# Hand-shake on the extra one-hot buffer between PE and DVE, plus a clean-up of build arguments, unused helpers and semaphore declarations

A Trainium2 kernel in raw Bass, reviewed for correctness before it was run.

## The reference

~~~python
import numpy as np
import jax
import jax.numpy as jnp
def _softmax(x, axis=-1):
    return jax.nn.softmax(x, axis=axis)
def _gelu(x):
    return jax.nn.gelu(x, approximate=True)
def _silu(x):
    return jax.nn.silu(x)
def _sigmoid(x):
    return jax.nn.sigmoid(x)
def _layernorm(x, axis=-1, eps=1e-05):
    m = jnp.mean(x, axis=axis, keepdims=True)
    v = jnp.var(x, axis=axis, keepdims=True)
    return (x - m) / jnp.sqrt(v + eps)
def _scatter_add(tgt, idx, src, axis=0):
    return tgt.at[idx].add(src)
def _segment_sum(src, seg, n):
    return jax.ops.segment_sum(src, seg, n)
kernel_name = 'mk_gnn_resnorm_d1_gnn_r8_8e77fd'
def setup_inputs(seed: int=0):
    np.random.seed(seed)
    _w = jnp.asarray
    def _rec_inputs():
        import jax
        import jax.numpy as jnp
        _gk = jax.random.key(seed)
        x = -0.000202 + 1 * jax.random.normal(jax.random.fold_in(_gk, 1), (12500, 128), jnp.float32)
        _s = jax.random.randint(jax.random.fold_in(_gk, 2), (200000,), 0, 12500, jnp.int32)
        _d = jax.random.randint(jax.random.fold_in(_gk, 3), (200000,), 0, 12500, jnp.int32)
        _loop = jnp.arange(12500, dtype=jnp.int32)
        src = jnp.concatenate([_s, _d, _loop])
        dst = jnp.concatenate([_d, _s, _loop])
        _o = jnp.argsort(dst, stable=True)
        src = src[_o]
        dst = dst[_o]
        edge_attr_64 = -5.3897e-05 + 0.999841 * jax.random.normal(jax.random.fold_in(_gk, 11), (412500, 64), jnp.float32)
        return (x, src, dst, edge_attr_64)
    x, src, dst, edge_attr_64 = _rec_inputs()
    def _L0_gnn_setup():
        import jax, jax.numpy as jnp
        import numpy as np
        N, E, D, DE, H = (6250, 50000, 128, 64, 8)
        EPS = 1e-05
        SLOPE = 0.2
        key = jax.random.key(seed)
        ks = jax.random.split(key, 16)
        def lin(k, fan_in, fan_out):
            return (jax.random.normal(k, (fan_in, fan_out), jnp.float32) / np.sqrt(fan_in)).astype(jnp.float32)
        return {'node_features': jax.random.normal(ks[0], (N, D), jnp.float32), 'edge_features': jax.random.normal(ks[1], (E, DE), jnp.float32), 'Wn': lin(ks[2], D, D), 'bn': jnp.zeros((D,), jnp.float32), 'Wq': lin(ks[3], D, D), 'bq': jnp.zeros((D,), jnp.float32), 'Wk': lin(ks[4], D, D), 'bk': jnp.zeros((D,), jnp.float32), 'Wv': lin(ks[5], D, D), 'bv': jnp.zeros((D,), jnp.float32), 'We': lin(ks[6], DE, D), 'be': jnp.zeros((D,), jnp.float32), 'A1': lin(ks[7], 3 * D, D), 'b1': jnp.zeros((D,), jnp.float32), 'A2': lin(ks[8], D, H), 'b2': jnp.zeros((H,), jnp.float32), 'gamma': jnp.ones((D,), jnp.float32), 'beta': jnp.zeros((D,), jnp.float32), 'edge_index': jax.random.randint(ks[9], (2, E), 0, N, dtype=jnp.int32)}
    _L0_gnn_all = _L0_gnn_setup()
    _L0_gnn_in = {k: v for k, v in _L0_gnn_all.items() if k in ('Wn', 'bn', 'Wq', 'bq', 'Wk', 'bk', 'Wv', 'bv', 'We', 'be', 'A1', 'b1', 'A2', 'b2', 'gamma', 'beta')}
    del _L0_gnn_all
    return {'x': x, 'src': src, 'dst': dst, 'edge_attr_64': edge_attr_64, 'L0_gnn_Wn': _L0_gnn_in['Wn'], 'L0_gnn_bn': _L0_gnn_in['bn'], 'L0_gnn_Wq': _L0_gnn_in['Wq'], 'L0_gnn_bq': _L0_gnn_in['bq'], 'L0_gnn_Wk': _L0_gnn_in['Wk'], 'L0_gnn_bk': _L0_gnn_in['bk'], 'L0_gnn_Wv': _L0_gnn_in['Wv'], 'L0_gnn_bv': _L0_gnn_in['bv'], 'L0_gnn_We': _L0_gnn_in['We'], 'L0_gnn_be': _L0_gnn_in['be'], 'L0_gnn_A1': _L0_gnn_in['A1'], 'L0_gnn_b1': _L0_gnn_in['b1'], 'L0_gnn_A2': _L0_gnn_in['A2'], 'L0_gnn_b2': _L0_gnn_in['b2'], 'L0_gnn_gamma': _L0_gnn_in['gamma'], 'L0_gnn_beta': _L0_gnn_in['beta']}
def reference(x, src, dst, edge_attr_64, L0_gnn_Wn, L0_gnn_bn, L0_gnn_Wq, L0_gnn_bq, L0_gnn_Wk, L0_gnn_bk, L0_gnn_Wv, L0_gnn_bv, L0_gnn_We, L0_gnn_be, L0_gnn_A1, L0_gnn_b1, L0_gnn_A2, L0_gnn_b2, L0_gnn_gamma, L0_gnn_beta):
    import jax
    import jax.numpy as jnp
    def _L0_gnn_ref(node_features, edge_features, Wn, bn, Wq, bq, Wk, bk, Wv, bv, We, be, A1, b1, A2, b2, gamma, beta, edge_index):
        import jax, jax.numpy as jnp
        import numpy as np
        N, E, D, DE, H = (6250, 50000, 128, 64, 8)
        EPS = 1e-05
        SLOPE = 0.2
        num_nodes = node_features.shape[0]
        h = node_features @ Wn + bn
        q = node_features @ Wq + bq
        k = node_features @ Wk + bk
        v = node_features @ Wv + bv
        eh = edge_features @ We + be
        src, tgt = (edge_index[0], edge_index[1])
        attn_in = jnp.concatenate([q[src], k[tgt], eh], axis=-1)
        hmid = jax.nn.leaky_relu(attn_in @ A1 + b1, SLOPE)
        scores = jax.nn.leaky_relu(hmid @ A2 + b2, SLOPE)
        w = jax.nn.softmax(scores.mean(axis=-1), axis=0)
        out = jax.ops.segment_sum(w[:, None] * v[tgt], src, num_segments=num_nodes)
        y = h + out
        mu = y.mean(axis=-1, keepdims=True)
        var = y.var(axis=-1, keepdims=True)
        return gamma * (y - mu) / jnp.sqrt(var + EPS) + beta
    edge_index = jnp.stack([src, dst])
    x = _layernorm(x + _L0_gnn_ref(x, edge_attr_64, L0_gnn_Wn, L0_gnn_bn, L0_gnn_Wq, L0_gnn_bq, L0_gnn_Wk, L0_gnn_bk, L0_gnn_Wv, L0_gnn_bv, L0_gnn_We, L0_gnn_be, L0_gnn_A1, L0_gnn_b1, L0_gnn_A2, L0_gnn_b2, L0_gnn_gamma, L0_gnn_beta, edge_index), axis=-1)
    return x
_drawn_inputs = setup_inputs
def setup_inputs(seed=0):
    import zlib
    import numpy as np
    out = dict(_drawn_inputs(seed))
    spreads = {'L0_gnn_bn': (0.0, 0.1),
     'L0_gnn_bq': (0.0, 0.8),
     'L0_gnn_bk': (0.0, 0.8),
     'L0_gnn_bv': (0.0, 2.0),
     'L0_gnn_be': (0.0, 0.8),
     'L0_gnn_b1': (0.0, 0.8),
     'L0_gnn_b2': (0.0, 0.8),
     'L0_gnn_gamma': (1.0, 0.2),
     'L0_gnn_beta': (0.0, 0.1)}
    factors = {'edge_attr_64': 55.476,
     'L0_gnn_Wq': 64.0,
     'L0_gnn_Wk': 58.138,
     'L0_gnn_Wv': 64.0,
     'L0_gnn_We': 56.515,
     'L0_gnn_A1': 55.839,
     'L0_gnn_A2': 53.817}
    for name, (base, spread) in spreads.items():
        noise = np.random.default_rng([zlib.crc32(name.encode()), seed]).standard_normal(out[name].shape)
        drawn = base * np.exp(spread * noise) if base else spread * noise
        out[name] = jnp.asarray(drawn.astype(out[name].dtype))
    for name, factor in factors.items():
        out[name] = (out[name] * factor).astype(out[name].dtype)
    return out
~~~

## The kernel before

This version passed the check below.

Parts that the change does not touch are left out, as marked.

~~~python
from contextlib import ExitStack
import numpy as np
import concourse.bass as bass
from concourse import mybir
F32 = mybir.dt.float32
BF16 = mybir.dt.bfloat16
I32 = mybir.dt.int32
ALU = mybir.AluOpType
ACT = mybir.ActivationFunctionType
AX_X = mybir.AxisListType.X
RED = bass.bass_isa.ReduceOp
P = 128
GROUP = 512
TILES = GROUP // P
PAIR = 2 * GROUP
PT = PAIR // P
CHUNK = 7
EXTRA = 3
SLOPE = 0.2
EPS = 1e-5
KEY = 8192.0
def largest_divisor(n, most):
    return max(d for d in range(1, most + 1) if n % d == 0)
def roll(eng, total, peel, ring, step):
    for n in range(peel):
        step(n, n % ring, n // ring)
    assert (total - peel) % ring == 0 and total > peel
    with eng.Fori(0, (total - peel) // ring) as i:
        for u in range(ring):
            n = peel + u
            step(n + ring * i, n % ring, n // ring + i)
def wait(eng, sem, value):
    if not isinstance(value, int) or value > 0:
        eng.wait_ge(sem, value)
def build(nc, x_rows, x_aligned, x_strided, edges, src_pairs, dst_pairs, src_tiles, dst_tiles, wqT, wkT, weT, wv, wn,
          bn, bq, bk, bv, be, A1, b1, A2, b2, gamma, beta, out):
    n_pad, D = x_rows.shape
    H = A2.shape[1]
    DE = weT.shape[1]
    pairs = edges.shape[0]
    groups = 2 * pairs
    tiles = PT * pairs
    chunks, _, CW = x_aligned.shape
    blocks = chunks * CHUNK
    n_edges = N_EDGES[0]
    assert CW == CHUNK * P and blocks * P == n_pad and D == P and 2 * DE == P and tiles < KEY
    info_parts = largest_divisor(groups, P)
    info_cols = groups // info_parts
    key_parts = largest_divisor(tiles, P)
    key_cols = tiles // key_parts
    pq_dram = nc.dram_tensor("pq_dram", (n_pad, D), F32).ap()
    sum_dram = nc.dram_tensor("sum_dram", (n_pad + P, D), F32).ap()
    span_dram = nc.dram_tensor("span_dram", (groups, 2), I32).ap()
    with ExitStack() as ctx:
        def sb(name, shape, dt):
            return ctx.enter_context(nc.sbuf_tensor(name, shape, dt))
        def ps(name, shape, dt):
            return ctx.enter_context(nc.psum_tensor(name, shape, dt))
        def sem(name):
            return ctx.enter_context(nc.semaphore(name))
        pk = sb("pk", [P, blocks + EXTRA, 3, P], BF16)
        xa = sb("xa", [P, 2, CW], F32)
        stage = sb("stage", [P, 2, CW], F32)
        pk_rest = sb("pk_rest", [P, 2, CW], F32)
        pk_mid = sb("pk_mid", [P, 2, CW], BF16)
        w_in = sb("w_in", [P, 2, P], F32)
        we_in = sb("we_in", [P, 2, P], F32)
        a1_in = sb("a1_in", [P, 3, P], F32)
        wv_sb = sb("wv_sb", [P, P], F32)
        wn_sb = sb("wn_sb", [P, P], F32)
        a2_sb = sb("a2_sb", [P, H], F32)
        bcols = sb("bcols", [P, 3], F32)
        b1_row = sb("b1_row", [P, P], F32)
        b2_row = sb("b2_row", [P, H], F32)
        bv_row = sb("bv_row", [P, P], F32)
        bn_row = sb("bn_row", [P, P], F32)
        gamma_row = sb("gamma_row", [P, P], F32)
        beta_row = sb("beta_row", [P, P], F32)
# ... lines 79 to 87 left out
        ones_b = sb("ones_b", [P, 1], BF16)
        spans = sb("spans", [info_parts, 8, info_cols], I32)
        span_row = sb("span_row", [1, groups, 2], I32)
        rounds_f = sb("rounds_f", [1, groups], F32)
        sums_f = sb("sums_f", [1, groups], F32)
        zeros_f = sb("zeros_f", [1, groups], F32)
        info = sb("info", [1, groups, 4], I32)
        edge = sb("edge", [P, 2, GROUP], F32)
        dst_b = sb("dst_b", [P, 2, PAIR], I32)
        src_i = sb("src_i", [P, 2, PT], I32)
        rows = sb("rows", [P, 4, TILES, P], F32)
        onehot = sb("onehot", [P, 2, GROUP], BF16)
        extra = sb("extra", [P, EXTRA, GROUP], BF16)
        sloped = sb("sloped", [P, 2, GROUP], F32)
        hidden = sb("hidden", [P, 2, GROUP], F32)
        head_b = sb("head_b", [P, PT, H], F32)
        head_l = sb("head_l", [P, PT, H], F32)
        score = sb("score", [P, tiles], F32)
        cols = sb("cols", [P, 16], F32)
        nonzero = sb("nonzero", [P, tiles], BF16)
        key = sb("key", [P, key_cols], F32)
        flag = sb("flag", [P, key_cols], F32)
        count_i = sb("count_i", [1, 1], I32)
        tile_i = sb("tile_i", [1, 1], I32)
        seg_row = sb("seg_row", [P, P], I32)
        seg_col = sb("seg_col", [P, 2], I32)
        seg_f = sb("seg_f", [P, 8], F32)
        seg_to = sb("seg_to", [P, 1], I32)
        seg_x = sb("seg_x", [P, P], F32)
        seg_w = sb("seg_w", [P, P], F32)
        seg_s = sb("seg_s", [P, P], F32)
        seg_t = sb("seg_t", [P, P], F32)
        seg_o = sb("seg_o", [P, P], F32)
        pk_words = pk[:, :, :, :].rearrange("p b c n -> p (b c n)").bitcast(F32)
        half_cols = (info_cols + 1) // 2
        span_in = pk_words[0:info_parts, 0:info_cols * GROUP].bitcast(I32)
        x_res = pk_words[:, 0:blocks * P]
        stats = sb("stats", [P, 2, CHUNK, 6], F32)
        moments = sb("moments", [P, 2, CHUNK, 2], F32)
        std = sb("std", [P, 2, CHUNK], F32)
        rstd = sb("rstd", [P, 2, CHUNK], F32)
        shift = sb("shift", [P, 2, CHUNK], F32)
        y = sb("y", [P, 2, CW], F32)
        wide = [ps(f"wide{i}", [P, 1024], F32) for i in range(2)]
        pre = [ps(f"pre{i}", [P, GROUP], F32) for i in range(2)]
        heads = [ps(f"heads{i}", [P, 512], F32) for i in range(2)]
        s_weights = sem("weights_loaded")
        s_const = sem("constants_made")
        s_rep = sem("bias_columns_repeated")
        s_fold = sem("weights_folded")
        s_folded = sem("folded_copied")
        s_iota = sem("iota_made")
        s_cast = sem("constants_cast")
        s_span_in = sem("dst_for_spans_loaded")
        s_span = sem("span_steps")
        s_span_out = sem("spans_stored")
        s_span_row = sem("spans_back")
        s_info = sem("info_steps")
        s_xa = [sem(f"nodes_loaded{i}") for i in range(2)]
        s_pq_mm = sem("pq_products")
        s_pq_stage = sem("pq_staged")
        s_pq_out = [sem(f"pq_stored{i}") for i in range(2)]
        s_xk = [sem(f"nodes_loaded_again{i}") for i in range(2)]
        s_pk_mm = sem("pk_products")
        s_pk_hi = sem("pk_high_made")
        s_pk_rest = sem("pk_rest_made")
        s_pk_mid = sem("pk_mid_made")
        s_pk_lo = sem("pk_low_made")
        s_sum_init = sem("sums_started")
        s_edge = [sem(f"edges_loaded{i}") for i in range(2)]
        s_dst = [sem(f"dst_loaded{i}") for i in range(2)]
        s_src = [sem(f"src_loaded{i}") for i in range(2)]
        s_rows = [sem(f"rows_gathered{i}") for i in range(4)]
        s_onehot = sem("onehot_ready")
        s_extra = sem("extra_onehots_ready")
        s_extra_used = sem("extra_onehots_used")
        s_pre = sem("pre_ready")
        s_sloped = sem("sloped_ready")
        s_hidden = sem("hidden_ready")
        s_heads = sem("heads_ready")
        s_head_b = sem("heads_biased")
        s_head_l = sem("heads_relued")
        s_score = sem("scores_ready")
        s_soft = sem("softmax_steps")
        s_max = sem("maximum_ready")
        s_exp = sem("exponentials_ready")
        s_total = sem("total_ready")
        s_counts = sem("tile_counts_ready")
        s_left = sem("tiles_counted")
        s_seg_key = sem("segment_key_steps")
        s_seg_max = sem("segment_key_reduced")
        s_seg_tile = sem("segment_tile_known")
        s_seg_in = sem("segment_indices_loaded")
        s_seg_x = sem("segment_rows_gathered")
        s_seg = sem("segment_steps")
        s_seg_mm = sem("segment_products")
        s_seg_add = sem("segment_added")
        s_xs = [sem(f"node_columns_loaded{i}") for i in range(2)]
        s_res = sem("residual_loaded")
        s_sum = [sem(f"sums_loaded{i}") for i in range(2)]
        s_h = sem("node_products")
        s_y = sem("y_ready")
        s_stat = sem("stats_steps")
        s_std = sem("std_ready")
        s_norm = sem("normed")
        s_gam = sem("gamma_applied")
        s_z = sem("residual_added")
        s_out = [sem(f"out_stored{i}") for i in range(2)]
        pq_chunks = pq_dram.rearrange("(p c j) d -> c p (j d)", c=chunks, j=CHUNK)
        sum_chunks = sum_dram[0:n_pad, :].rearrange("(p c j) d -> c p (j d)", c=chunks, j=CHUNK)
        out_chunks = out.rearrange("(p c j) d -> c p (j d)", c=chunks, j=CHUNK)
        x_res_dram = x_rows.rearrange("(p b) d -> p (b d)", p=P)
        WEIGHT_DMAS = 17
        MADE = 9
        block = ctx.enter_context(nc.Block())
        @block.sync
        def _(sp):
            A1_parts = A1.rearrange("(c p) n -> p c n", p=P)
            sp.dma_start(w_in[:, 0, :], wqT).then_inc(s_weights, 16)
            sp.dma_start(a1_in[:, :, :], A1_parts).then_inc(s_weights, 16)
            sp.dma_start(xa[:, 0, :], x_strided[0]).then_inc(s_xa[0], 16)
            sp.dma_start(xa[:, 1, :], x_strided[1]).then_inc(s_xa[1], 16)
            def pq_step(c, slot, turn):
                sp.wait_ge(s_pq_mm, c - 1)
                sp.dma_start(xa[:, slot, :], x_strided[bass.ds(c, 1), :, :].rearrange("a p n -> (a p) n")).then_inc(
                    s_xa[slot], 16)
                sp.wait_ge(s_pq_stage, c - 1)
                pq_store(c - 2, slot)
            def pq_store(c, slot):
                sp.dma_start(pq_chunks[bass.ds(c, 1), :, :].rearrange("a p n -> (a p) n"),
                             stage[:, slot, :]).then_inc(s_pq_out[slot], 16)
            for c in range(2, 4):
                pq_step(c, c % 2, c // 2)
            with sp.Fori(0, (chunks - 4) // 2) as i:
                for u in range(2):
                    pq_step(4 + u + 2 * i, u, 2 + i)
            for c in range(2):
# ... lines 225 to 229 left out
            def pair_step(q, slot, turn):
                wait(sp, s_pre, 2 * q - 2)
                sp.dma_start(src_i[:, slot, :], src_pairs[bass.ds(q, 1), :, :].rearrange("a p n -> (a p) n")).then_inc(
                    s_src[slot], 16)
# ... lines 234 to 273 left out
            def node_step(c, slot, turn):
                wait(sp, s_y, c - 1)
                if turn is not None:
                    sp.dma_start(xa[:, slot, :], x_strided[bass.ds(c, 1), :, :].rearrange("a p n -> (a p) n")).then_inc(
# ... lines 278 to 293 left out
        def _(pool):
            pool.iota(iota_i[:, :], [[P, P]], base=0, channel_multiplier=1).then_inc(s_iota, 1)
            pool.iota(row_i[:, :], [[1, P]], base=0, channel_multiplier=0).then_inc(s_iota, 1)
            pool.memset(ones_f[:, :], 1.0).then_inc(s_const, 1)
            pool.memset(ident[:, :], 0.0).then_inc(s_const, 1)
# ... lines 299 to 301 left out
            pool.wait_ge(s_const, 5)
            pool.affine_select(out=ident[:, :], in_=ident[:, :], compare_op=ALU.not_equal, fill=1.0, base=0,
                               pattern=[[-1, P]], channel_multiplier=1).then_inc(s_const, 1)
            pool.affine_select(out=before[:, :], in_=ones_f[:, :], compare_op=ALU.is_gt, fill=0.0, base=0,
                               pattern=[[-1, P]], channel_multiplier=1).then_inc(s_const, 1)
            pool.memset(key[:, :], 0.0).then_inc(s_const, 1)
# ... lines 308 to 310 left out
            def pair_step(q, slot, turn):
                for h in range(2):
                    pool.wait_ge(s_const, MADE)
                    if h == 0:
                        pool.wait_ge(s_src[slot], 16 * (turn + 1))
                    wait(pool, s_pre, 2 * q + h - 3)
                    for k in range(TILES):
                        pool.indirect_dma_start(
# ... lines 319 to 356 left out
        def _(act):
# ... lines 358 to 361 left out
            act.dma_start(wn_sb[:, :], wn).then_inc(s_weights, 16)
            act.dma_start(a2_sb[:, :], A2).then_inc(s_weights, 16)
            for n, b in enumerate((bq, bk, be)):
                act.dma_start(bcols[:, n:n + 1], b.rearrange("(p a) -> p a", a=1)).then_inc(s_weights, 16)
            act.dma_start(span_in, dst_pairs.rearrange("(p a) n -> p (a n)", p=info_parts)
                          if pairs % info_parts == 0 else
                          dst_pairs.rearrange("a n -> (a n)").rearrange("(p m) -> p m", p=info_parts)).then_inc(
                s_span_in, 16)
            for t, b in ((b1_row, b1), (b2_row, b2), (bv_row, bv), (bn_row, bn), (gamma_row, gamma), (beta_row, beta)):
                act.dma_start(t[:, :], b.rearrange("(a n) -> a n", a=1).to_broadcast([P, b.shape[0]])).then_inc(
                    s_weights, 16)
            act.wait_ge(s_span, 7)
# ... lines 374 to 378 left out
            def pk_step(c, slot, turn):
# ... lines 380 to 382 left out
                act.wait_ge(s_pk_rest, c + 1)
                wait(act, s_pk_lo, c - 1)
                act.copy(pk_mid[:, slot, :], pk_rest[:, slot, :]).then_inc(s_pk_mid, 1)
            roll(act, chunks, 2, 2, pk_step)
# ... lines 387 to 389 left out
            def pair_step(q, slot, turn):
                for h in range(2):
                    act.wait_ge(s_pre, 2 * q + h + 1)
                    wait(act, s_hidden, 2 * q + h - 1)
                    act.mul(sloped[:, h, :], pre[h][:, :], SLOPE).then_inc(s_sloped, 1)
            roll(act, pairs, 3, 2, pair_step)
# ... lines 396 to 405 left out
                        v = y[:, slot, j * P:(j + 1) * P]
                        last = act.activation(v, v, ACT.Identity, bias=shift[:, slot, j:j + 1],
                                              scale=rstd[:, slot, j:j + 1])
                    last.then_inc(s_norm, 1)
            roll(act, chunks, 2, 2, norm_step)
        @block.tensor
        def _(pe):
            pe.wait_ge(s_weights, 16 * WEIGHT_DMAS)
            pe.wait_ge(s_const, 6)
            pe.wait_ge(s_cast, 2)
            fold = wide[0][:, 0:512].rearrange("p (c n) -> p c n", c=4)
            pe.matmul(fold[:, 0, :], w_in[:, 0, :], a1_in[:, 0, :], start=True, stop=True)
            pe.matmul(fold[:, 1, :], w_in[:, 1, :], a1_in[:, 1, :], start=True, stop=True)
            pe.matmul(fold[:, 2, :], we_in[:, 0, :], a1_in[:, 2, :], start=True, stop=True)
            pe.matmul(fold[:, 3, :], we_in[:, 1, :], a1_in[:, 2, :], start=True, stop=True)
            pe.wait_ge(s_rep, 1)
            for n in range(3):
                last = pe.matmul(wide[1][:, 0:P], b_rep[:, n, :], a1_in[:, n, :], start=(n == 0), stop=(n == 2))
            last.then_inc(s_fold, 1)
            pe.wait_ge(s_folded, 2)
            def table(c, slot, turn, which, loaded, done, free_sem, free):
                pe.wait_ge(loaded[slot], 16 * (turn + 1))
                wait(pe, free_sem, free)
                for j in range(CHUNK):
                    last = pe.matmul(wide[slot][:, j * P:(j + 1) * P], xa[:, slot, j * P:(j + 1) * P],
                                     w_fold[:, which, :], start=True, stop=True)
                last.then_inc(done, 1)
            roll(pe, chunks, 2, 2, lambda c, slot, turn: table(c, slot, turn, 0, s_xa, s_pq_mm, s_pq_stage, c - 1))
            pe.wait_ge(s_pq_stage, chunks)
            roll(pe, chunks, 2, 2, lambda c, slot, turn: table(c, slot, turn, 1, s_xk, s_pk_mm, s_pk_rest, c - 1))
            pe.wait_ge(s_pk_lo, chunks)
            pe.wait_ge(s_pk_hi, chunks)
            pe.wait_ge(s_info, 4)
            flat = pk[:, :, :, :].rearrange("p b c n -> p (b c n)")
            def head_products(g, h, q):
                pe.wait_ge(s_hidden, g + 1)
                wait(pe, s_head_b, q - 1)
            def score_mm(h, slot):
                for k in range(TILES):
                    at = (h * TILES + k) * H
                    last = pe.matmul(heads[slot][:, at:at + H], hidden[:, h, k * P:(k + 1) * P], a2_sb[:, :],
                                     start=True, stop=True)
                last.then_inc(s_heads, 1)
            def pair_step(q, slot, turn):
                for h in range(2):
                    g = 2 * q + h
                    first = pe.value_load(info[0:1, bass.ds(g, 1), 0:1].rearrange("a b c -> a (b c)"),
                                          min_val=0, max_val=blocks - 1)
                    n_extra = pe.value_load(info[0:1, bass.ds(g, 1), 1:2].rearrange("a b c -> a (b c)"),
                                            min_val=0, max_val=blocks // EXTRA + 1)
                    n_before = pe.value_load(info[0:1, bass.ds(g, 1), 2:3].rearrange("a b c -> a (b c)"),
                                             min_val=0, max_val=groups * (blocks // EXTRA + 1))
                    if h == 0:
                        pe.wait_ge(s_edge[slot], 16 * (turn + 1))
                    wait(pe, s_hidden, g - 1)
                    pe.matmul(pre[h][:, :], w_fold[:, 2 + h, :], edge[:, slot, :], start=True, stop=False,
                              skip_group_check=True)
                    pe.wait_ge(s_onehot, g + 1)
                    for c in range(3):
                        pe.matmul(pre[h][:, :], flat[:, bass.ds(first * (3 * P) + c * P, P)], onehot[:, h, :],
                                  start=False, stop=False, skip_group_check=True)
                    with pe.If(n_extra > 0):
                        with pe.Fori(0, n_extra) as r:
                            pe.wait_ge(s_extra, n_before + r + 1)
                            done = (first + r * EXTRA).with_bounds(min_val=0, max_val=blocks - 1)
                            for w in range(EXTRA):
                                for c in range(3):
                                    at = done * (3 * P) + (1 + w) * 3 * P + c * P
                                    last = pe.matmul(pre[h][:, :], flat[:, bass.ds(at, P)], extra[:, w, :],
                                                     start=False, stop=False, skip_group_check=True)
                            last.then_inc(s_extra_used, 1)
                    pe.wait_ge(s_rows[2 * slot + h], 64 * (turn + 1))
                    for k in range(TILES):
# ... lines 479 to 481 left out
                    if h == 1:
                        pe.wait_ge(s_hidden, g)
                        wait(pe, s_head_b, q - 1)
                        score_mm(0, slot)
                    elif not isinstance(q, int) or q > 0:
                        pe.wait_ge(s_hidden, g)
                        score_mm(1, 1 - slot)
            roll(pe, pairs, 3, 2, pair_step)
            pe.wait_ge(s_hidden, groups)
            score_mm(1, (pairs - 1) % 2)
            pe.wait_ge(s_exp, 1)
# ... lines 493 to 507 left out
            def node_step(c, slot, turn):
                pe.wait_ge(s_xs[slot], 16 * (turn + 1))
                wait(pe, s_y, c - 1)
                for j in range(CHUNK):
                    last = pe.matmul(wide[slot][:, j * P:(j + 1) * P], xa[:, slot, j * P:(j + 1) * P], wn_sb[:, :],
# ... lines 513 to 516 left out
        def _(dve):
# ... lines 518 to 529 left out
            dve.wait_ge(s_span_in, 16)
            sv = span_in.rearrange("p (g n) -> p g n", g=info_cols)
            dve.tensor_reduce(spans[:, 0, :], sv, AX_X, ALU.min).then_inc(s_span, 1)
            dve.tensor_reduce(spans[:, 1, :], sv, AX_X, ALU.max).then_inc(s_span, 1)
# ... lines 534 to 548 left out
            def pq_step(c, slot, turn):
                dve.wait_ge(s_pq_mm, c + 1)
                wait(dve, s_pq_out[slot], 16 * turn)
                dve.tensor_tensor(stage[:, slot, :].rearrange("p (j d) -> p j d", j=CHUNK),
                                  wide[slot][:, 0:CW].rearrange("p (j d) -> p j d", j=CHUNK),
# ... lines 554 to 561 left out
                                  ALU.subtract).then_inc(s_pk_rest, 1)
                dve.wait_ge(s_pk_mid, c + 1)
                mid = pk_mid[:, slot, :].rearrange("p (j d) -> p j d", j=CHUNK)
                dve.tensor_copy(pk[:, bass.ds(c * CHUNK, CHUNK), 1, :], mid)
                dve.tensor_tensor(pk[:, bass.ds(c * CHUNK, CHUNK), 2, :], rest, mid, ALU.subtract).then_inc(s_pk_lo, 1)
            roll(dve, chunks, 2, 2, pk_step)
            dve.wait_ge(s_span_row, 16)
            dve.tensor_copy(rounds_f[:, :], span_row[:, :, 1]).then_inc(s_info, 1)
            dve.wait_ge(s_info, 1)
            dve.wait_ge(s_const, 5)
            dve.tensor_tensor_scan(sums_f[:, :], rounds_f[:, :], zeros_f[:, :], 0.0, ALU.add, ALU.add).then_inc(
                s_info, 1)
            dve.wait_ge(s_info, 2)
            dve.tensor_copy(info[:, :, 0:2], span_row[:, :, :]).then_inc(s_info, 1)
            dve.tensor_tensor(info[:, :, 2], sums_f[:, :], rounds_f[:, :], ALU.subtract).then_inc(s_info, 1)
            dve.wait_ge(s_info, 4)
            dve.wait_ge(s_weights, 16 * WEIGHT_DMAS)
            def windows(q, slot, turn, h):
                    g = 2 * q + h
                    dst = dst_b[:, slot, h * GROUP:(h + 1) * GROUP]
                    first = dve.value_load(info[0:1, bass.ds(g, 1), 0:1].rearrange("a b c -> a (b c)"),
                                           min_val=0, max_val=blocks - 1)
                    n_extra = dve.value_load(info[0:1, bass.ds(g, 1), 1:2].rearrange("a b c -> a (b c)"),
                                             min_val=0, max_val=blocks // EXTRA + 1)
                    n_before = dve.value_load(info[0:1, bass.ds(g, 1), 2:3].rearrange("a b c -> a (b c)"),
                                              min_val=0, max_val=groups * (blocks // EXTRA + 1))
                    if h == 0:
                        dve.wait_ge(s_dst[slot], 16 * (turn + 1))
                    wait(dve, s_pre, g - 1)
                    dve.tensor_scalar(onehot[:, h, :], dst, iota_f[:, bass.ds(first, 1)], None,
                                      ALU.is_equal).then_inc(s_onehot, 1)
                    with dve.If(n_extra > 0):
                        with dve.Fori(0, n_extra) as r:
                            dve.wait_ge(s_extra_used, n_before + r)
                            done = (first + r * EXTRA).with_bounds(min_val=0, max_val=blocks - 1)
                            for w in range(EXTRA):
                                last = dve.tensor_scalar(extra[:, w, :], dst,
                                                         iota_f[:, bass.ds(done + (1 + w), 1)], None,
                                                         ALU.is_equal)
                            last.then_inc(s_extra, 1)
            def relu(g, h):
                dve.wait_ge(s_sloped, g + 1)
                wait(dve, s_heads, g - 1)
                dve.tensor_tensor(hidden[:, h, :], pre[h][:, :], sloped[:, h, :], ALU.max).then_inc(s_hidden, 1)
            def scores(q, slot):
                dve.wait_ge(s_heads, 2 * q + 2)
                dve.tensor_tensor(head_b[:, :, :], heads[slot][:, 0:PT * H].rearrange("p (t h) -> p t h", h=H),
                                  b2_row[:, None, :].to_broadcast([P, PT, H]), ALU.add).then_inc(s_head_b, 1)
                dve.wait_ge(s_head_b, q + 1)
                dve.scalar_tensor_tensor(out=head_l[:, :, :], in0=head_b[:, :, :], scalar=SLOPE, in1=head_b[:, :, :],
                                         op0=ALU.mult, op1=ALU.max).then_inc(s_head_l, 1)
                dve.wait_ge(s_head_l, q + 1)
                dve.tensor_reduce(score[:, bass.ds(q * PT, PT)], head_l[:, :, :], AX_X, ALU.add).then_inc(s_score, 1)
            def pair_step(q, slot, turn):
                windows(q, slot, turn, 0)
                if not isinstance(q, int) or q > 0:
                    relu(2 * q - 1, 1)
                windows(q, slot, turn, 1)
                relu(2 * q, 0)
                if not isinstance(q, int) or q > 0:
                    scores(q - 1, 1 - slot)
            roll(dve, pairs, 3, 2, pair_step)
            relu(groups - 1, 1)
            scores(pairs - 1, (pairs - 1) % 2)
            dve.wait_ge(s_score, pairs)
            full = n_edges // P
            if n_edges % P:
                dve.tensor_scalar(cols[:, 4:5], iota_f[:, 0:1], float(n_edges % P), -0.5, ALU.is_lt,
                                  ALU.add).then_inc(s_cast, 1)
                dve.wait_ge(s_cast, 6)
# ... lines 632 to 640 left out
            if full < tiles:
                dve.memset(score[:, full:tiles], -3e38).then_inc(s_cast, 1)
                dve.wait_ge(s_cast, 9 if n_edges % P else 6)
            dve.wait_ge(s_soft, 1)
            dve.tensor_reduce(cols[:, 0:1], score[:, :], AX_X, ALU.max).then_inc(s_soft, 1)
# ... lines 646 to 665 left out
            dve.wait_ge(s_seg_key, 2)
            left = dve.value_load(count_i[0:1, 0:1], min_val=1, max_val=tiles)
            with dve.Fori(0, left) as i:
                dve.tensor_reduce(cols[:, 8:9], key[:, :], AX_X, ALU.max).then_inc(s_seg_key, 1)
                dve.wait_ge(s_seg_max, i + 1)
                dve.tensor_scalar(tile_i[:, :], cols[0:1, 9:10], -1.0, KEY, ALU.mult, ALU.add).then_inc(s_seg_tile, 1)
                dve.scalar_tensor_tensor(out=key[:, :], in0=key[:, :], scalar=cols[:, 9:10], in1=key[:, :],
                                         op0=ALU.not_equal, op1=ALU.mult).then_inc(s_seg_key, 1)
                dve.wait_ge(s_const, MADE)
                dve.wait_ge(s_seg_tile, i + 1)
                t = dve.value_load(tile_i[0:1, 0:1], min_val=0, max_val=tiles - 1)
                dve.tensor_scalar(seg_f[:, 0:1], score[:, bass.ds(t, 1)], cols[:, 5:6], None, ALU.mult).then_inc(
                    s_seg, 1)
                dve.wait_ge(s_seg_in, 48 * i + 48)
                dve.tensor_copy(seg_f[:, 1:2], seg_col[:, 0:1]).then_inc(s_seg, 1)
                dve.wait_ge(s_seg, 10 * i + 2)
                dve.tensor_scalar(seg_w[:, :], seg_row[:, :], seg_f[:, 1:2], seg_f[:, 0:1], ALU.is_equal,
                                  ALU.mult).then_inc(s_seg, 1)
                dve.wait_ge(s_seg_mm, 2 * i + 1)
                dve.tensor_copy(seg_t[:, :], pre[0][:, 0:P]).then_inc(s_seg, 1)
                dve.scalar_tensor_tensor(out=seg_s[:, :], in0=seg_row[:, :], scalar=seg_f[:, 1:2], in1=before[:, :],
                                         op0=ALU.is_equal, op1=ALU.mult).then_inc(s_seg, 1)
                dve.wait_ge(s_seg, 10 * i + 5)
                dve.tensor_reduce(seg_f[:, 2:3], seg_s[:, :], AX_X, ALU.max).then_inc(s_seg, 1)
                dve.tensor_tensor(seg_f[:, 3:4], iota_f[:, 0:1], seg_f[:, 1:2], ALU.subtract).then_inc(s_seg, 1)
                dve.wait_ge(s_seg, 10 * i + 7)
                dve.tensor_scalar(seg_f[:, 4:5], seg_f[:, 3:4], float(n_pad), seg_f[:, 2:3], ALU.add,
                                  ALU.mult).then_inc(s_seg, 1)
                dve.wait_ge(s_seg, 10 * i + 8)
                dve.tensor_tensor(seg_to[:, :], seg_f[:, 4:5], seg_f[:, 1:2], ALU.add).then_inc(s_seg, 1)
                dve.wait_ge(s_seg_mm, 2 * i + 2)
                dve.tensor_copy(seg_o[:, :], pre[0][:, P:2 * P]).then_inc(s_seg, 1)
                dve.wait_ge(s_seg_add, 16 * i + 16)
            def moments_of(slot, base):
                for j in range(CHUNK):
                    dve.bn_stats(stats[:, slot, j, :], y[:, slot, j * P:(j + 1) * P]).then_inc(s_bn, 1)
            def node_step(c, slot, turn):
                dve.wait_ge(s_h, c + 1)
                dve.wait_ge(s_sum[slot], 16 * (turn + 1))
                wait(dve, s_out[slot], 16 * turn)
                dve.tensor_tensor(y[:, slot, :], wide[slot][:, 0:CW], stage[:, slot, :], ALU.add).then_inc(s_y, 1)
                for n in range(2):
                    if n == 0:
                        dve.wait_ge(s_y, c + 1)
                    else:
                        dve.wait_ge(s_gam, 2 * c + 2)
                        dve.tensor_tensor(y[:, slot, :], y[:, slot, :], x_res[:, bass.ds(c * CW, CW)],
                                          ALU.add).then_inc(s_z, 1)
                        dve.wait_ge(s_z, c + 1)
                    for j in range(CHUNK):
                        last = dve.bn_stats(stats[:, slot, j, :], y[:, slot, j * P:(j + 1) * P])
                    last.then_inc(s_bn, 1)
                    dve.wait_ge(s_const, MADE)
                    dve.wait_ge(s_bn, 2 * c + n + 1)
                    for j in range(CHUNK):
                        last = dve.bn_aggr(moments[:, slot, j, :], stats[:, slot, j, :])
                    last.then_inc(s_stat, 1)
                    dve.wait_ge(s_std, 2 * c + n + 1)
                    dve.reciprocal(rstd[:, slot, :], std[:, slot, :]).then_inc(s_stat, 1)
                    dve.wait_ge(s_stat, 6 * c + 3 * n + 2)
                    dve.scalar_tensor_tensor(out=shift[:, slot, :], in0=moments[:, slot, :, 0], scalar=-1.0,
                                             in1=rstd[:, slot, :], op0=ALU.mult, op1=ALU.mult).then_inc(s_stat, 1)
            s_bn = sem("row_stats_ready")
            roll(dve, chunks, 2, 2, node_step)
N_EDGES = [0]
_ROWS = ("x_rows", "x_aligned", "x_strided", "edges", "src_pairs", "dst_pairs", "src_tiles", "dst_tiles", "wqT", "wkT",
         "weT", "wv", "wn", "bn", "bq", "bk", "bv", "be", "A1", "b1", "A2", "b2", "gamma", "beta")
def lay_out(x, src, dst, edge_attr_64, **w):
    x, src, dst, edge_attr = (np.asarray(a) for a in (x, src, dst, edge_attr_64))
    w = {k.replace("L0_gnn_", ""): np.asarray(v) for k, v in w.items()}
    n, d = x.shape
    e, de = edge_attr.shape
    step = P * CHUNK
    chunks = -(-n // step)
    chunks += chunks % 2
    pairs = -(-e // PAIR)
    pairs += 1 - pairs % 2
    xp = np.pad(x, ((0, chunks * step - n), (0, 0)))
    ep = np.pad(edge_attr, ((0, pairs * PAIR - e), (0, 0)))
    sp, dp = (np.pad(a, (0, pairs * PAIR - e), mode="edge") for a in (src, dst))
    arrays = {
        "x_rows": xp,
        "x_aligned": xp.reshape(chunks, step, d).transpose(0, 2, 1),
        "x_strided": xp.reshape(P, chunks, CHUNK, d).transpose(1, 3, 2, 0).reshape(chunks, d, step),
        "edges": ep.reshape(pairs, 2, GROUP, de).transpose(0, 1, 3, 2).reshape(pairs, 2 * de, GROUP),
        "src_pairs": sp.reshape(pairs, PT, P).transpose(0, 2, 1),
        "dst_pairs": dp.reshape(pairs, PAIR),
        "src_tiles": sp.reshape(pairs * PT, P),
        "dst_tiles": dp.reshape(pairs * PT, P),
        "wqT": w["Wq"].T, "wkT": w["Wk"].T, "weT": w["We"].T, "wv": w["Wv"], "wn": w["Wn"],
        "bn": w["bn"], "bq": w["bq"], "bk": w["bk"], "bv": w["bv"], "be": w["be"], "A1": w["A1"], "b1": w["b1"],
        "A2": w["A2"], "b2": w["b2"], "gamma": w["gamma"], "beta": w["beta"],
    }
    return {k: np.ascontiguousarray(arrays[k]) for k in _ROWS}
def kernel(**inputs):
    import concourse.bacc as bacc
    from concourse.bass_utils import run_bass_kernel_spmd
    n, d = inputs["x"].shape
    arrays = {f"in_{k}_dram": a for k, a in lay_out(**inputs).items()}
    nc = bacc.Bacc("TRN2", target_bir_lowering=False, num_devices=1)
    args = [nc.dram_tensor(k, a.shape, mybir.dt.from_np(a.dtype), kind="ExternalInput").ap() for k, a in arrays.items()]
    out = nc.dram_tensor("out_0_dram", (arrays["in_x_rows_dram"].shape[0], d), F32, kind="ExternalOutput").ap()
    N_EDGES[0] = inputs["edge_attr_64"].shape[0]
    build(nc, *args, out)
    r = run_bass_kernel_spmd(nc, [arrays], core_ids=[0])
    return r.results[0]["out_0_dram"][:n]
~~~

## The change

The change makes the free/used hand-shake on the `extra` one-hot buffer count from one. PE posts one initial credit on `s_extra_used` when its tables are ready, and DVE waits for `n_before + r + 1` instead of `n_before + r`, so no wait is for zero. The edge count becomes an argument of `build` instead of a module-level list. `s_bn` is declared with the other semaphores, and unused helpers and an unused constant are dropped.

~~~diff
--- before.py
+++ after.py
@@ -32,18 +32,17 @@
 def wait(eng, sem, value):
     if not isinstance(value, int) or value > 0:
         eng.wait_ge(sem, value)
 def build(nc, x_rows, x_aligned, x_strided, edges, src_pairs, dst_pairs, src_tiles, dst_tiles, wqT, wkT, weT, wv, wn,
-          bn, bq, bk, bv, be, A1, b1, A2, b2, gamma, beta, out):
+          bn, bq, bk, bv, be, A1, b1, A2, b2, gamma, beta, out, n_edges):
     n_pad, D = x_rows.shape
     H = A2.shape[1]
     DE = weT.shape[1]
     pairs = edges.shape[0]
     groups = 2 * pairs
     tiles = PT * pairs
     chunks, _, CW = x_aligned.shape
     blocks = chunks * CHUNK
-    n_edges = N_EDGES[0]
     assert CW == CHUNK * P and blocks * P == n_pad and D == P and 2 * DE == P and tiles < KEY
     info_parts = largest_divisor(groups, P)
     info_cols = groups // info_parts
     key_parts = largest_divisor(tiles, P)
@@ -118,9 +117,8 @@
         seg_s = sb("seg_s", [P, P], F32)
         seg_t = sb("seg_t", [P, P], F32)
         seg_o = sb("seg_o", [P, P], F32)
         pk_words = pk[:, :, :, :].rearrange("p b c n -> p (b c n)").bitcast(F32)
-        half_cols = (info_cols + 1) // 2
         span_in = pk_words[0:info_parts, 0:info_cols * GROUP].bitcast(I32)
         x_res = pk_words[:, 0:blocks * P]
         stats = sb("stats", [P, 2, CHUNK, 6], F32)
         moments = sb("moments", [P, 2, CHUNK, 2], F32)
@@ -187,8 +185,9 @@
         s_sum = [sem(f"sums_loaded{i}") for i in range(2)]
         s_h = sem("node_products")
         s_y = sem("y_ready")
         s_stat = sem("stats_steps")
+        s_bn = sem("row_stats_ready")
         s_std = sem("std_ready")
         s_norm = sem("normed")
         s_gam = sem("gamma_applied")
         s_z = sem("residual_added")
@@ -435,12 +434,10 @@
             roll(pe, chunks, 2, 2, lambda c, slot, turn: table(c, slot, turn, 1, s_xk, s_pk_mm, s_pk_rest, c - 1))
             pe.wait_ge(s_pk_lo, chunks)
             pe.wait_ge(s_pk_hi, chunks)
             pe.wait_ge(s_info, 4)
+            pe.sem_inc(s_extra_used, 1)
             flat = pk[:, :, :, :].rearrange("p b c n -> p (b c n)")
-            def head_products(g, h, q):
-                pe.wait_ge(s_hidden, g + 1)
-                wait(pe, s_head_b, q - 1)
             def score_mm(h, slot):
                 for k in range(TILES):
                     at = (h * TILES + k) * H
                     last = pe.matmul(heads[slot][:, at:at + H], hidden[:, h, k * P:(k + 1) * P], a2_sb[:, :],
@@ -591,9 +588,9 @@
                     dve.tensor_scalar(onehot[:, h, :], dst, iota_f[:, bass.ds(first, 1)], None,
                                       ALU.is_equal).then_inc(s_onehot, 1)
                     with dve.If(n_extra > 0):
                         with dve.Fori(0, n_extra) as r:
-                            dve.wait_ge(s_extra_used, n_before + r)
+                            dve.wait_ge(s_extra_used, n_before + r + 1)
                             done = (first + r * EXTRA).with_bounds(min_val=0, max_val=blocks - 1)
                             for w in range(EXTRA):
                                 last = dve.tensor_scalar(extra[:, w, :], dst,
                                                          iota_f[:, bass.ds(done + (1 + w), 1)], None,
@@ -695,11 +692,8 @@
                 dve.tensor_tensor(seg_to[:, :], seg_f[:, 4:5], seg_f[:, 1:2], ALU.add).then_inc(s_seg, 1)
                 dve.wait_ge(s_seg_mm, 2 * i + 2)
                 dve.tensor_copy(seg_o[:, :], pre[0][:, P:2 * P]).then_inc(s_seg, 1)
                 dve.wait_ge(s_seg_add, 16 * i + 16)
-            def moments_of(slot, base):
-                for j in range(CHUNK):
-                    dve.bn_stats(stats[:, slot, j, :], y[:, slot, j * P:(j + 1) * P]).then_inc(s_bn, 1)
             def node_step(c, slot, turn):
                 dve.wait_ge(s_h, c + 1)
                 dve.wait_ge(s_sum[slot], 16 * (turn + 1))
                 wait(dve, s_out[slot], 16 * turn)
@@ -724,11 +718,9 @@
                     dve.reciprocal(rstd[:, slot, :], std[:, slot, :]).then_inc(s_stat, 1)
                     dve.wait_ge(s_stat, 6 * c + 3 * n + 2)
                     dve.scalar_tensor_tensor(out=shift[:, slot, :], in0=moments[:, slot, :, 0], scalar=-1.0,
                                              in1=rstd[:, slot, :], op0=ALU.mult, op1=ALU.mult).then_inc(s_stat, 1)
-            s_bn = sem("row_stats_ready")
             roll(dve, chunks, 2, 2, node_step)
-N_EDGES = [0]
 _ROWS = ("x_rows", "x_aligned", "x_strided", "edges", "src_pairs", "dst_pairs", "src_tiles", "dst_tiles", "wqT", "wkT",
          "weT", "wv", "wn", "bn", "bq", "bk", "bv", "be", "A1", "b1", "A2", "b2", "gamma", "beta")
 def lay_out(x, src, dst, edge_attr_64, **w):
     x, src, dst, edge_attr = (np.asarray(a) for a in (x, src, dst, edge_attr_64))
@@ -764,8 +756,7 @@
     arrays = {f"in_{k}_dram": a for k, a in lay_out(**inputs).items()}
     nc = bacc.Bacc("TRN2", target_bir_lowering=False, num_devices=1)
     args = [nc.dram_tensor(k, a.shape, mybir.dt.from_np(a.dtype), kind="ExternalInput").ap() for k, a in arrays.items()]
     out = nc.dram_tensor("out_0_dram", (arrays["in_x_rows_dram"].shape[0], d), F32, kind="ExternalOutput").ap()
-    N_EDGES[0] = inputs["edge_attr_64"].shape[0]
-    build(nc, *args, out)
+    build(nc, *args, out, inputs["edge_attr_64"].shape[0])
     r = run_bass_kernel_spmd(nc, [arrays], core_ids=[0])
     return r.results[0]["out_0_dram"][:n]
~~~

## The check

The check is the build for the chip, then a run in the instruction-level simulator with its race detector on. The run must end, and the outputs must be finite and agree with the reference within bounds. The ways it can end:

A. it passes
B. a data race: two accesses to the same memory (SBUF, PSUM or DRAM) that nothing orders, a PSUM bank conflict among them
C. a semaphore race: a wait that different increments can meet, or an increment or clear that is not ordered with a wait and can change what the wait sees
D. deadlock or hang: instructions wait on each other for ever, whether the build finds the cycle, the simulator stops, or the run times out
E. NaN or inf turns up in an output or on the way
F. wrong values: finite, but they differ from the reference by more than the check allows
G. a read of memory that was never written or still holds another tile's data, or an access out of bounds
H. the build refuses the kernel: no space, an operand or instruction that the hardware rules do not allow, or a check of the builder such as low-precision accumulation
I. the chip stops the program with an error

## The review, before the run

**The `extra` hand-shake (riskiest).** DVE writes `extra[:, w, :]` and PE reads it in nine matmuls per round. DVE to PE is ordered by `last.then_inc(s_extra, 1)` against `pe.wait_ge(s_extra, n_before + r + 1)`, which is unchanged. PE to DVE is the edited direction.

- The seed `pe.sem_inc(s_extra_used, 1)` stands outside `roll`, so it runs once.
- First round of all: `n_before = 0`, `r = 0`. DVE waits for 1, which is the seed, and fills `extra`; `s_extra` becomes 1. PE runs nine matmuls and `s_extra_used` becomes 2.
- The next round, in the same group or a later one, waits for 2, so the previous matmuls have finished reading.
- In general DVE waits for the seed plus `n_before + r` finished rounds, exactly the old condition. An off-by-one would need the seed or the `+ 1` alone; both are present.

**Can two increments meet one wait?** The seed comes from a sequencer-type instruction and later increments from matmul completions. The Trainium skill's PSUM page warns that a sequencer increment does not show that earlier matmuls finished. Nothing here relies on that, because the seed only says the buffer has never been used. The first matmul increment cannot overtake the seed: its round waits on `s_extra >= 1`, which DVE posts only after seeing the seed. Each later increment is chained the same way through `s_extra`, so every wait value has one possible increment.

**Deadlock.** The seed follows PE's waits on `s_pk_lo`, `s_pk_hi` and `s_info`.
- DVE finishes `pk_step` and posts `s_info` 4 before it enters `windows`.
- The old version made the same PE waits before any `s_extra_used` increment, and no wait on `s_extra_used` precedes them on DVE.
- DVE may now pause at its first extra round until PE arrives, but PE needs nothing from DVE in between. No cycle.

**Register expression.** PE already waits on `n_before + r + 1` with the same bounds (806 groups, 98 blocks), so the builder accepts that form and range.

**`s_bn`.** It is the same semaphore, entered earlier in the `ExitStack`. The count is unchanged; only the allocation order moves. Increments are two per chunk, and the waits `2 * c + n + 1` match.

**`n_edges`.** `_ROWS` has 24 names. `build` takes `nc`, those 24, `out` and `n_edges`, and the call `build(nc, *args, out, inputs["edge_attr_64"].shape[0])` matches. With 412500 edges, `full` is 3222, the remainder is 84 and `tiles` is 3224, as before.

**Removed names.**
- `head_products` has no caller in the visible PE code, which uses `score_mm`.
- `moments_of` has no caller; `node_step` runs `bn_stats` inline.
- `half_cols` is not used by `span_in`, which takes all 13 columns on 62 partitions, nor by the visible reductions.
- A use in the omitted lines would be a `NameError` at build. The whole-range span load and reductions make that unlikely.

**Unchanged and safe.**
- The `pre` and `heads` banks, the `wide` slots, the gather rings, the softmax and the segment loop keep their operands and waits.
- `span_in` and `x_res` still alias `pk` with the same extents, 6656 and 12544 of 19392 words.
- No arithmetic, dtype or layout changes, so the numerics stay as they were.
- No new memory is read, so there is no new uninitialised access.

**Least trusted.** `pe.sem_inc(s_extra_used, 1)` is the only new instruction. The doubts are whether the builder offers it on PE in this form, and whether the race detector dislikes a semaphore fed by both a bare increment and matmul completions. The ordering argument above answers the second.

Chances: A 87%, B 2%, C 4%, D 2%, E 0.5%, F 1%, G 0.5%, H 2.5%, I 0.5%.

Forecast: A.

## The result

The version passed the check.

## Which parts matter

Each of these was run through the same check:

- the change without its part at lines 439 to 595 (from `flat = pk[:, :, :, :].rearrange("p b c n -> p (b c n)")`) of the kernel before: passed the check
- the change without its part at lines 699 to 701 (from `def moments_of(slot, base):`) of the kernel before: passed the check

## Why

The edited hand-shake has two halves that cancel. PE posts `pe.sem_inc(s_extra_used, 1)` once, outside `roll`. DVE then waits for `n_before + r + 1` where it used to wait for `n_before + r`.

For the first round of all, `n_before` and `r` are both 0. DVE waits for 1, which the seed supplies. It fills `extra` and posts `s_extra`, which lets PE pass `pe.wait_ge(s_extra, n_before + r + 1)`. PE's last matmul raises `s_extra_used` to 2, the value the next round waits for. Each round therefore still needs `n_before + r` finished rounds, as before. Each wait value has a single increment that completes it, because PE cannot finish a round before DVE has seen the credit for it.

**The seed's place.** On PE it stands after the waits on `s_pk_lo`, `s_pk_hi` and `s_info`, and before the first `pe.wait_ge(s_extra, ...)`. DVE posts its share of those earlier semaphores before `windows`. DVE may pause at its first extra round, but PE reaches the seed without needing anything from that round.

**Slips that would break it (not run).**
- The `+ 1` without the seed would hang at the first extra round. DVE would stand at `dve.wait_ge(s_extra_used, n_before + r + 1)`, before it fills `extra`. PE would stand at its wait on `s_extra`, before the matmuls that post `s_extra_used`.
- The seed without the `+ 1` would, as far as `s_extra_used` goes, let DVE refill `extra` one round too early.

**What else orders `extra`.** Before each group DVE also executes `wait(dve, s_pre, g - 1)`. ACT's wait `2 * q + h + 1` shows one `s_pre` count per group, so the matmuls of group `g - 2` and earlier are finished by then. Only rounds in the same group or in neighbouring groups depend on `s_extra_used` alone.

On these inputs a 128-node block holds about 33 × 128 = 4224 edges, or about 8 groups. If `n_extra` follows the number of blocks a group spans, whose computation is in lines left out, extra rounds come one at a time and about eight groups apart. The tight case then does not arise in this check.

**The part runs.** Without the part at lines 439 to 595 the kernel also passed. The seed is inserted directly before line 439 and the wait is line 595, so the part most likely holds both halves and the run restores the old hand-shake. Had the seed stayed, the wait would have been one credit too lax, and `s_pre` could still have ordered these inputs. The pass does not separate the two readings. The kernel before, which has the old hand-shake, passed as well, so the hand-shake edit is not needed for a pass. Keeping `moments_of` passed too, as expected of a helper that nothing printed calls.

**The rest.** `s_bn` keeps its increments and waits and is only declared earlier. The edge count reaches `build` as the last argument, with the same value. `half_cols` and `head_products` are gone and the build raised no objection. None of these was run alone, except as part of the passing whole.

## On a chip

The simulator pass does not show a chip run. The Trainium skill's PSUM page warns that an increment on a sequencer-only instruction does not show that earlier matmuls have finished; the code does not ask that of the seed, which only says that `extra` has not been used yet. Rounds in the same or neighbouring groups, where `s_extra_used` alone protects `extra`, would remain to be tried; that rests on the code and on the edge-count estimate.

## The review in hindsight

The forecast was right. The deciding step was "An off-by-one would need the seed or the `+ 1` alone; both are present", backed by the count from the first round and by the check that PE needs nothing from DVE between its table waits and the seed.

One gap is real. The review treated `s_extra_used` as the only protection in the PE-to-DVE direction and did not bring in `wait(dve, s_pre, g - 1)`, which stands a few lines above in `windows`. That wait already orders rounds two or more groups apart. Nor did it estimate how often rounds occur: about 33 edges per node and 128 nodes per block put them roughly eight groups apart, if `n_extra` follows the blocks a group spans. Both facts would have shown that even a credit one too lax might get past this check. They do not change the letter.

## What to carry to other kernels

When a hand-shake is shifted to count from one, check that the initial credit and the shifted wait change together, that the credit is posted once, and that the poster reaches it without needing anything that the waiter does after its wait for it. Look as well for other semaphores that already order the same buffer, and work out how often the guarded case occurs in the test inputs. A pass both with the edit and without it shows that the edit neither breaks that check nor is needed for it, not that the hand-shake was put under strain.
